# A change to a kernel

A Trainium2 kernel in raw Bass. Each change is traced through the code before it is run; then its result is given, and at the end why.

## The inputs

From the reference program:

~~~python
kernel_name = 'mk_seq_postln_d1_jaxref_r8_d1e1ea'
~~~

The reference program's inputs, by name, type and shape:

~~~text
L0_attn_x: float32 [2, 1024, 256]
L0_attn_wq_w: float32 [256, 256]
L0_attn_wq_b: float32 [256]
L0_attn_wk_w: float32 [64, 256]
L0_attn_wk_b: float32 [64]
L0_attn_wv_w: float32 [64, 256]
L0_attn_wv_b: float32 [64]
L0_attn_cp_w: float32 [256, 256]
L0_attn_cp_b: float32 [256]
L0_ffn_gate_w: float32 [16, 256]
L0_ffn_gate_b: float32 [16]
L0_ffn_w1_shared: float32 [256, 176]
L0_ffn_w2_shared: float32 [176, 256]
L0_ffn_w3_shared: float32 [256, 176]
L0_ffn_w1_routed: float32 [16, 256, 176]
L0_ffn_w2_routed: float32 [16, 176, 256]
L0_ffn_w3_routed: float32 [16, 256, 176]
~~~

## The kernel

This version passes the check below. Parts that the changes do not touch are left out, as marked.

~~~python
from contextlib import ExitStack
import concourse.bass as bass
import numpy as np
from concourse import mybir
F32 = mybir.dt.float32
F32R = mybir.dt.float32r
BF16 = mybir.dt.bfloat16
U16 = mybir.dt.uint16
U32 = mybir.dt.uint32
ALU = mybir.AluOpType
ACT = mybir.ActivationFunctionType
AX_X = mybir.AxisListType.X
P = 128
B, T, C = 2, 1024, 256
NH, G = 16, 4
NKV = NH // G
HD = C // NH
KVW = NKV * HD
KC = C // P
TT = T // P
HALF = 512
NHALF = T // HALF
TH = HALF // P
NE, HID, TOPK = 16, 176, 4
HALL = (NE + 1) * HID
NCH = -(-HALL // P)
NCR = NE * HID // P
LAST = HALL - (NCH - 1) * P
EPS = 1e-5
NEG = -1e30
I32 = mybir.dt.int32
GROUPS = B * T // HALF
PROBROWS = 3 * NE
PAIRS = ((0, 0), (0, 1), (0, 2), (1, 0), (1, 1), (2, 0))
ROWS = len(PAIRS) * HD
MROWS = 2
QROWS = ROWS + MROWS
NSLOT = 3
NPROB = 3
assert NHALF * NKV == TT
NREST = 4
WLOADS, WLOADS1, WLOADS2 = 7, 3, 4
NT = B * TT
NX = NE + 1
KA, KB, KB2 = P, HID - P, 64
REG = B * T + P
META = 3 * TOPK
ROW = C + META
NTILE = 2 * -(-(B * T * TOPK // P + NE) // 2)
NRP = NTILE // 2
NSHP = NT // 2
EARLY = NSHP - TH // 2
NPAIR = NRP + NSHP
FAR = B * T * TOPK
NXS, NYS, NSEL, AHEAD = 3, 2, 6, 3
HEADGROUPS = [(b, q, g) for b in range(B) for q in range(NHALF) for g in range(NKV)]
NK = len(HEADGROUPS)
def max_units(q):
    if q:
        return [(i, (h,), (i + 1) * P, 2 * HALF) for i in range(TH, TT) for h in range(G)]
    units = [(0, (0, 1, 2, 3), P, P), (1, (0, 1, 2, 3), 2 * P, 2 * P)]
    for i in (2, 3):
        units += [(i, (0, 1), (i + 1) * P, HALF), (i, (2, 3), (i + 1) * P, HALF)]
    return units
def exp_steps(q):
    return [(j, max(0, P * (j - TH * q)), j >= TH * q) for j in range(TH * (q + 1))]
def first_items(b):
    items = [("xT", b, k, 0) for k in range(KC)] + [("proj", b, 0, 0), ("proj", b, 1, 0)]
    items += [("xT", b, k, 1) for k in range(KC)]
    if b == 0:
        items = [("wT", 0), ("wT", 1)] + items + [("wT", 2)]
    return items + [("v", b), ("proj", b, 2, 0)]
def later_items(b):
    return [("proj", b, m, 1) for m in range(KC + 1)] + ([("wT", 3)] if b == 0 else [])
def rows_items(b, q):
    items = []
    for s in range(TH + 3):
        for lag, name in ((0, "yT"), (1, "cp"), (2, "ln"), (3, "x1T")):
            if 0 <= s - lag < TH:
                items.append((name, b, q * TH + s - lag))
    return items + [("gate", b, q), ("route", b, q), ("rank", b, q)]
S_KINDS = ("proj", "v", "smax", "mrow", "norm", "cp", "gate", "rank", "list")
T_KINDS = ("wT", "xT", "st", "yT", "x1T")
STEPS = [(k, n) for k, (_, q, _) in enumerate(HEADGROUPS) for n in range(len(exp_steps(q)))]
STEP_NO = {s: n for n, s in enumerate(STEPS)}
HOP = 0.2
LAND = 2.3
# ... lines 88 to 101 left out
    if kind in ("st", "pv"):
# ... lines 103 to 107 left out
def plan(pace=1.0, lead=4):
    seq, done = [], {}
    clock = {"pe": 8.0, "act": 8.0, "dve": 10.0, "sp": 8.0, "pool": 8.0}
    rings = {"T": [], "S": []}
    def ready(item):
        kind = item[0]
# ... lines 114 to 178 left out
        if kind in S_KINDS and len(rings["S"]) >= 2:
            at_ = max(at_, rings["S"][-2])
        if kind in T_KINDS and len(rings["T"]) >= 3:
# ... lines 182 to 187 left out
        kind = item[0]
        if kind in ("split", "evac"):
# ... lines 190 to 194 left out
        if kind in ("kload", "qload"):
# ... lines 196 to 198 left out
        kind = item[0]
# ... lines 200 to 208 left out
        if kind in T_KINDS:
            rings["T"].append(end + HOP)
        if kind in S_KINDS:
# ... lines 212 to 219 left out
        elif kind in ("kload", "qload"):
# ... lines 221 to 225 left out
        elif kind in ("ln", "gate"):
# ... lines 227 to 254 left out
    while any(streams):
        best = None
        for rank, stream in enumerate(streams):
# ... lines 258 to 268 left out
            key = (wait if wait > 0.05 else 0.0, rank)
            if best is None or key < best[0]:
                best = (key, stream)
        item = best[1].pop(0)
        put(item)
    return seq
def weight_units():
    first = [("wA", 3 * c, min(3 * c + 3, NX)) for c in range(6)]
    loads = {k: [first[k]] for k in range(6)}
    loads[8] = [("wU", 0), ("wU", 1)]
    loads[9] = [("wU", 2), ("wU", 3), ("wB", 0, 3)]
    loads[10] = [("wU", 4), ("wB", 3, 6), ("wB", 6, 9)]
    loads[11] = [("wU", 5), ("wB", 9, 12)]
    loads[12] = [("wU", 6), ("wB", 12, 15)]
    loads[13] = [("wU", 7), ("wU", 8), ("wB", 15, NX)]
    loads[14] = [("wU", 9)]
    return loads
def with_weights(seq):
    out, waiting, scatters, since = [], [], [], 0
    loads = weight_units()
    for item in seq:
# ... lines 290 to 297 left out
        if item[0] == "rank":
            scatters += [("scat",) + item[1:] + (n,) for n in range(TH * TOPK)]
            since = 0
        if scatters and since % 6 == 5:
            out.append(scatters.pop(0))
    return out + [("wsplit",) + u for u in waiting] + scatters
LASTU = [("wU", s) for s in range(10, NX)]
def rows_steps():
    b, q = B - 1, NHALF - 1
    steps = []
    for s in range(TH + 3):
        steps.append([(name, b, q * TH + s - lag) for lag, name in ((0, "yT"), (1, "cp"), (2, "ln"), (3, "x1T"))
                      if 0 <= s - lag < TH])
    steps += [[("gate", b, q)], [("route", b, q)], [("rank", b, q)], [("list",)]]
    return steps
SEQ = with_weights(plan())
STEPS_LATE = rows_steps()
LATE = [item for step in STEPS_LATE for item in step]
FIRST = [item for step in STEPS_LATE[:-3] for item in step]
SLOTS = {(-2, 1): STEPS_LATE[-3], (-1, 1): STEPS_LATE[-2], (0, 1): STEPS_LATE[-1]}
def late(i, second):
    return SLOTS.get((i, second), [])
def count(*kinds):
    return {item: n + 1 for n, item in enumerate(i for i in SEQ + LATE if i[0] in kinds)}
S_NO, T_NO = count(*S_KINDS), count(*T_KINDS)
BEFORE_LATE = {"S": sum(i[0] in S_KINDS for i in SEQ), "T": sum(i[0] in T_KINDS for i in SEQ)}
PV_NO, EVAC_NO = count("pv"), count("evac")
PROJ_NO, CP_NO, LN_NO = count("proj"), count("cp"), count("ln")
SEL_NO = {item: n + 1 for n, item in enumerate(
    i for i in SEQ if i[0] == "st" and i[3] == G - 1 and exp_steps(HEADGROUPS[i[1]][1])[i[2]][2])}
LASTCP, LASTRANK = ("cp", B - 1, TT - 1), ("rank", B - 1, NHALF - 1)
LAST_AT = {0: LASTU[0:2], 1: LASTU[2:4], 3: LASTU[4:6], 4: LASTU[6:]}
BASE, TOP = 16512, 229344
CONSTS = 15
QAT = (1, 2, 0)
BOUNDED = "counted on the chip from 16 experts and 80 tiles"
WORDER = [i[1:] for i in SEQ if i[0] == "wsplit"]
AORDER = [u for u in WORDER if u[0] != "wB"]
BORDER = [u for u in WORDER if u[0] == "wB"]
def attention_moe(nc, x, wq_w, wq_b, wk_w, wk_b, wv_w, wv_b, cp_w, cp_b, gate_w, gate_b,
                  w1_shared, w2_shared, w3_shared, w1_routed, w2_routed, w3_routed,
                  rot_q, rot_k, expert_of, iota_e, out):
    xs_dram = nc.dram_tensor("xs_scratch", (NX * REG, ROW), F32, kind="Internal").ap()
    y4_dram = nc.dram_tensor("y4_scratch", (FAR, C), F32, kind="Internal").ap()
    ctx = ExitStack()
    with ctx:
        def sem(name):
            return ctx.enter_context(nc.semaphore(name))
        def pb(name, shape, dt=F32, stack=ctx):
            return stack.enter_context(nc.psum_tensor(name, shape, dt))
        place = [BASE]
        def sb(name, shape, dt=F32):
            width = 2 if dt is BF16 else 4
            size = -(-int(np.prod(shape[1:])) * width // 32) * 32
            t = nc.alloc_sbuf_tensor_at(name, shape, dt, offset=place[0])
            place[0] += size
            assert place[0] <= TOP, name
            return t
        ident = sb("ident", [P, P])
# ... lines 357 to 360 left out
        eps_pow = sb("eps_pow", [P, TH])
        x1row = sb("x1row", [P, NT, ROW])
        padrow = sb("padrow", [P, ROW])
        cpb_b = sb("cpb_b", [P, C])
        gwT = sb("gwT", [P, KC, NE])
# ... lines 366 to 369 left out
        one16 = sb("one16", [P, NE])
        base = sb("base", [P, NE])
        jcol = sb("jcol", [P, 1])
        j128 = sb("j128", [P, 1])
# ... lines 374 to 377 left out
        idx = sb("idx", [P, TH, 8], U32)
        hit = sb("hit", [P, TH, TOPK, NE])
        pick = sb("pick", [P, TH, NE], BF16)
        tsum = sb("tsum", [P, TH, 1])
        trec = sb("trec", [P, TH, 1])
        slotf = sb("slotf", [P, TH, NE])
        slots = sb("slots", [P, TH, TOPK])
        slotu = sb("slotu", [P, GROUPS, TH, TOPK], U32)
        nt = sb("nt", [P, 4, NE])
        er = sb("er", [P, 4])
        rep = sb("rep", [P, 2, P])
        E_b = sb("E_b", [P, NTILE])
        EI = sb("EI", [1, NTILE], I32)
        RI = sb("RI", [1, NTILE], I32)
        BI = sb("BI", [1, NE], I32)
        MX = sb("MX", [P, G, TH])
        M2 = sb("M2", [P, MROWS, G * TH], BF16)
        MT = sb("MT", [MROWS * G * TH, P], BF16)
# ... lines 396 to 398 left out
        rs1 = sb("rs1", [P, 3, 1])
        eqs = sb("eqs", [P, NSEL, 2, TOPK])
        prs = sb("prs", [P, NSEL, 2, 2, TOPK])
        dst = sb("dst", [P, NSEL, 2], U32)
        st2 = sb("st2", [P, 2, 6])
        mv2 = sb("mv2", [P, NSHP, 2, 2])
        ve2 = sb("ve2", [P, NSHP, 2])
        rs2 = sb("rs2", [P, NSHP, 2])
        sh2 = sb("sh2", [P, NSHP, 2])
        work = place[0]
        xh = sb("xh", [P, 2, 2, KC, P], F32R)
# ... lines 410 to 419 left out
        assert work_end <= place[0]
        at_wA = place[0]
        wA = sb("wA", [P, NX, 2, C], F32R)
        weights = place[0]
        wB = sb("wB", [P, NX, C], F32R)
        wU = sb("wU", [P, NX, 2, KC, 2 * HID], F32R)
        place[0] = at_wA
        wA_raw = sb("wA_raw", [P, NX, 2, C])
        wB_raw = sb("wB_raw", [P, NX, C])
        wU_raw = sb("wU_raw", [P, NX, 2, KC, 2 * HID])
        weights_end = place[0]
        xs = sb("xs", [P, NXS, 2, ROW])
        ys = sb("ys", [P, NYS, 2, C])
        moe_end = place[0]
        place[0] = weights_end - NX * 2 * KC * 2 * HID * 4 + 2 * KC * 2 * HID * 4
        y4 = sb("y4", [P, NT, TOPK, C])
        assert place[0] <= weights_end
        place[0] = weights
        wq_n = sb("wq_n", [P, KC, C])
        wk_n = sb("wk_n", [KVW, C])
        wv_n = sb("wv_n", [KVW, C])
        cp_n = sb("cp_n", [P, KC, C])
        gw_n = sb("gw_n", [NE, C])
        rq = sb("rq", [P, KC, P])
        rk = sb("rk", [KVW, KVW])
        bq_n = sb("bq_n", [P, KC])
        bk_n = sb("bk_n", [KVW, 1])
        bv_b = sb("bv_b", [P, KVW])
        wqT = sb("wqT", [P, KC, C])
        wkT = sb("wkT", [P, KC, KVW])
        wvT = sb("wvT", [P, KC, KVW])
# ... lines 451 to 455 left out
        KS = [sb("KS0", [QROWS, NKV, T], BF16)]
        V = [sb("V0", [P, TT, NKV, 2 * HD])]
# ... lines 458 to 461 left out
        QS = sb("QS", [QROWS, NSLOT, 2 * G, HALF], BF16)
# ... lines 463 to 465 left out
        O = sb("O", [P, 2, HALF])
# ... lines 467 to 532 left out
        s_xh = sem("s_xh")
        s_xl = sem("s_xl")
        s_up = sem("s_up")
        s_h1 = sem("s_h1")
        s_z = sem("s_z")
        s_tanh = sem("s_tanh")
        s_g = sem("s_g")
        s_gT = sem("s_gT")
        s_gh = sem("s_gh")
        s_gl = sem("s_gl")
        s_down = sem("s_down")
        s_y0 = sem("s_y0")
        s_y1 = sem("s_y1")
        s_eq = sem("s_eq")
        s_sel = sem("s_sel")
        s_ysc = [sem(f"s_ysc{i}") for i in range(NYS)]
        s_y4 = [sem(f"s_y4_{i}") for i in range(NSHP)]
        s_shift = sem("s_shift")
        s_st2 = sem("s_st2")
        s_var2 = sem("s_var2")
        s_rstd2 = sem("s_rstd2")
        s_norm2 = sem("s_norm2")
        s_out = sem("s_out")
        block = ctx.enter_context(nc.Block())
        x1 = x1row[:, :, 0:C]
        ID, WT, DT = slice(C, C + TOPK), slice(C + TOPK, C + 2 * TOPK), slice(C + 2 * TOPK, ROW)
        def tile_of(b, i):
            return b * TT + i
        def shared(m):
            return m < EARLY or m >= EARLY + NRP
        def shared_pair(m):
            return m if m < EARLY else m - NRP
        def weight_part(u):
            kind = u[0]
            if kind == "wA":
                return [a[:, u[1]:u[2], n, :] for a, n in ((wA, 0), (wA, 1), (wA_raw, 1))]
            return [a[:, u[1], n, :, :] for a, n in ((wU, 0), (wU, 1), (wU_raw, 1))]
        def loads_of(u):
            return {"wA": 2 if u[1] == 0 else 1, "wB": 4 if u[1] == 0 else 2, "wU": 2}[u[0]]
        @block.sync
        def _(sp):
            def xload(b, half):
                t0 = b * T + half * HALF
                i0 = b * TT + half * TH
                sp.dma_start(x1[:, i0:i0 + TH, :],
                             x[t0:t0 + HALF, :].rearrange("(i p) c -> p i c", p=P)).then_inc(s_x[b][half], 16)
            sp.dma_start(wq_n[:, :, :], wq_w.rearrange("(m p) c -> p m c", p=P)).then_inc(s_wload, 16)
# ... lines 580 to 585 left out
            def keys_part(b, half, part):
                c = slice(half * HALF, (half + 1) * HALF)
                sp.wait_ge((s_part1, s_part2, s_part3)[part], PROJ_NO[("proj", b, 0, half)])
                if (part, half) == (0, 0):
                    sp.wait_ge(s_ones, b + 1)
                for a, pair in enumerate(PAIRS):
                    if pair[1] == part:
                        sp.dma_start(KS[b][a * HD:(a + 1) * HD, :, c], kp[:, part, c]).then_inc(s_kload[b][half], 16)
            def queries_part(s, part):
                b, q, g = HEADGROUPS[2 * s]
                m = g // 2
                sp.wait_ge((s_part1, s_part2, s_part3)[part], PROJ_NO[("proj", b, 1 + m, q)])
                for a, pair in enumerate(PAIRS):
                    if pair[0] == part:
                        sp.dma_start(QS[a * HD:(a + 1) * HD, QAT[s % NSLOT], :, :],
                                     qp[:, m, part, q * HALF:(q + 1) * HALF]).then_inc(s_qload[s % NSLOT], 16)
# ... lines 602 to 636 left out
            def run(item):
# ... lines 638 to 644 left out
                elif kind == "qload":
                    s = item[1]
                    if s >= NSLOT:
                        last = 2 * (s - NSLOT) + 1
                        sp.wait_ge(s_T, T_NO[("st", last, len(exp_steps(HEADGROUPS[last][1])) - 1, G - 1)])
                    if s:
                        for part in range(3):
                            queries_part(s, part)
                    if s == 0:
                        xload(1, 0)
                        xload(1, 1)
                    if s == 1:
                        sp.wait_ge(s_const, CONSTS)
                        sp.dma_start(xs_dram[NE * REG:NE * REG + NE * P, :].rearrange("(m p) c -> p m c", p=P),
                                     padrow[:, :].unsqueeze(1).to_broadcast([P, NE, ROW])).then_inc(s_pad, 16)
                elif kind == "mrow":
                    k = item[1]
                    sp.wait_ge(s_Sfree, S_NO[item])
                    g = HEADGROUPS[k][2]
                    sp.dma_start(QS[ROWS:QROWS, QAT[(k // 2) % NSLOT], g % 2 * G:(g % 2 + 1) * G, :]
                                 .rearrange("s h (i t) -> s (h i) t", t=P), MT[:, :]).then_inc(s_mrow, 16)
                elif kind == "wload":
                    freed(item[1:])
                    load_weights(item[1:])
            for item in SEQ:
                run(item)
            sp.wait_ge(s_pv, len(PV_NO))
            for u in LASTU[0:4]:
                load_weights(u)
            sp.wait_ge(s_S, S_NO[LASTCP])
            for u in LASTU[4:]:
                load_weights(u)
            sp.wait_ge(s_bi, 1)
            for e0 in range(0, NE, 4):
# ... lines 679 to 681 left out
                for row in rows:
                    sp.dma_start(xs_dram[bass.ds(row, P), :], padrow[:, :]).then_inc(s_pad, 16)
            sp.wait_ge(s_S, S_NO[("list",)])
            sp.wait_ge(s_Sfree, S_NO[("list",)])
            for h in range(GROUPS):
                sp.wait_ge(s_scat[h], 16 * TH * TOPK)
            sp.wait_ge(s_pad, 16 * NX)
            sp.wait_ge(s_wlob, len(BORDER))
            for n in range(NRP):
                if n % 2 == 0:
                    _, rows = nc.values_load_multi_w_load_instructions(
                        RI[0:1, 2 * n:2 * n + 4], engines=(mybir.EngineType.SP,), min_val=0, max_val=NX * REG - P,
                        skip_runtime_bounds_check_because=BOUNDED)
                if n >= NXS:
                    sp.wait_ge(s_xT, EARLY + n - NXS + 1)
                    sp.wait_ge(s_sel, n - NXS + 1)
                for t in range(2):
                    sp.dma_start(xs[:, n % NXS, t, :], xs_dram[bass.ds(rows[2 * (n % 2) + t], P), :]).then_inc(s_xs[n % NXS], 16)
            sp.wait_ge(s_up, EARLY + NRP)
            for i in range(NYS):
                sp.wait_ge(s_ysc[i], 32 * ((NRP - i + NYS - 1) // NYS))
            y4_rows = y4_dram.rearrange("(i p k) c -> p i (k c)", p=P, k=TOPK)
            for n in range(NSHP):
                sp.dma_start(y4[:, 2 * n:2 * n + 2, :, :].rearrange("p i k c -> p i (k c)"),
                             y4_rows[:, 2 * n:2 * n + 2, :]).then_inc(s_y4[n], 16)
            for n in range(NSHP):
                sp.wait_ge(s_norm2, 2 * (n + 1))
                sp.dma_start(out[2 * n * P:2 * (n + 1) * P, :].rearrange("(i p) c -> p i c", p=P),
                             x1[:, 2 * n:2 * n + 2, :]).then_inc(s_out, 16)
            sp.wait_ge(s_out, 16 * NSHP)
        @block.gpsimd
        def _(pool):
            chain = [0]
            def link(ins):
                chain[0] += 1
                ins.then_inc(s_pool, 1)
                pool.wait_ge(s_pool, chain[0])
            for m in (ident, ident_b, mask_b, padrow):
                nc.gpsimd.memset(m[:, :], 0.0).then_inc(s_const, 1)
            for m in (tri_b, ones_b):
                nc.gpsimd.memset(m[:, :], 1.0).then_inc(s_const, 1)
            pool.wait_ge(s_const, 6)
            for m in (ident, ident_b):
                nc.gpsimd.affine_select(out=m[:, :], in_=m[:, :], compare_op=ALU.not_equal, fill=1.0, base=0,
                                        pattern=[[-1, P]], channel_multiplier=1).then_inc(s_const, 1)
            nc.gpsimd.affine_select(out=mask_b[:, :], in_=mask_b[:, :], compare_op=ALU.is_ge, fill=NEG, base=0,
                                    pattern=[[-1, P]], channel_multiplier=1).then_inc(s_const, 1)
            nc.gpsimd.affine_select(out=tri_b[:, :], in_=tri_b[:, :], compare_op=ALU.is_ge, fill=0.0, base=-1,
                                    pattern=[[1, P]], channel_multiplier=-1).then_inc(s_const, 1)
            nc.gpsimd.memset(eps_pow[:, :], -0.5).then_inc(s_const, 1)
            nc.gpsimd.memset(padrow[:, ID], -1.0).then_inc(s_const, 1)
            pool.dma_start(cp_n[:, :, :], cp_w.rearrange("(m p) c -> p m c", p=P)).then_inc(s_wload2, 16)
            pool.dma_start(cpb_b[:, :], cp_b.partition_broadcast(P)).then_inc(s_wload2, 16)
            pool.dma_start(gb_b[:, :], gate_b.partition_broadcast(P)).then_inc(s_wload2, 16)
            pool.dma_start(iota_b[:, :], iota_e.partition_broadcast(P)).then_inc(s_wload2, 16)
            nc.gpsimd.iota(x1row[:, :, DT], pattern=[[P * TOPK, NT], [1, TOPK]], base=-FAR, channel_multiplier=TOPK,
                           allow_small_or_imprecise_dtypes=True).then_inc(s_const, 1)
            nc.gpsimd.iota(jcol[:, :], pattern=[[0, 1]], base=0, channel_multiplier=1,
                           allow_small_or_imprecise_dtypes=True).then_inc(s_const, 1)
            nc.gpsimd.iota(j128[:, :], pattern=[[0, 1]], base=0, channel_multiplier=P,
                           allow_small_or_imprecise_dtypes=True).then_inc(s_const, 1)
            def scatter_rows(b, q, n):
                h = b * NHALF + q
                i, k = divmod(n, TOPK)
                if n == 0:
                    pool.wait_ge(s_slot, h + 1)
                    pool.wait_ge(s_const, CONSTS)
                nc.gpsimd.indirect_dma_start(
                    xs_dram, bass.IndirectOffsetOnAxis(ap=slotu[:, h, i, k:k + 1], axis=0),
                    x1row[:, tile_of(b, q * TH + i), :], None, bounds_check=NX * REG - 1,
                    oob_is_err=False).then_inc(s_scat[h], 16)
            def run(item):
                kind = item[0]
                if kind == "split":
# ... lines 756 to 758 left out
                    part = (kp if m == 0 else qp[:, m - 1, :, :])[:, :, half * HALF:(half + 1) * HALF]
                    pool.wait_ge(s_part2, n + 1)
                    nc.gpsimd.tensor_tensor(part[:, 2, :], rest[0:rows, n % NREST, :], part[:, 1, :], ALU.subtract).then_inc(s_part3, 1)
                elif kind == "norm":
                    b, i = divmod(item[1], NHALF * NKV)
                    if item[1] == 0:
                        pool.wait_ge(s_wload2, 16 * WLOADS2)
                    if i == 0:
                        pool.wait_ge(s_T, T_NO[("xT", b, KC - 1, NHALF - 1)])
                    row = x1[:, tile_of(b, i), :]
                    nc.gpsimd.tensor_tensor(row, row, cpb_b[:, :], ALU.add).then_inc(s_res, 1)
                elif item in SEL_NO:
                    _, k, n, _ = item
                    pool.wait_ge(s_Tfree, T_NO[item])
                    blk = prob[:, (PV_NO[("pv", k, n)] - 1) % NPROB, :, 0:P]
                    nc.gpsimd.affine_select(out=blk, in_=blk, compare_op=ALU.is_ge, fill=0.0, base=0,
                                            pattern=[[0, G], [1, P]], channel_multiplier=-1).then_inc(s_diag, 1)
                elif kind == "cp":
                    n = CP_NO[item] - 1
                    pool.wait_ge(s_var, n + 1)
                    nc.gpsimd.tensor_tensor(rs1[:, n % 3, :], ve1[:, n % 3, :], eps_pow[:, 0:1], ALU.pow).then_inc(s_rstd, 1)
                elif kind == "wzero":
                    pool.wait_ge(s_part3, len(PROJ_NO))
                    pool.wait_ge(s_Sfree, max(S_NO[("v", B - 1)], S_NO[("proj", B - 1, KC, 1)]))
                    nc.gpsimd.memset(wB_raw[:, :, :], 0.0).then_inc(s_wzero, 1)
                elif kind == "wsplit":
                    u = item[1:]
                    if u[0] == "wB":
                        return
                    pool.wait_ge(s_whi, WORDER.index(u) + 1)
                    hi, lo, raw = weight_part(u)
                    nc.gpsimd.tensor_tensor(lo, raw, hi.bitcast(F32), ALU.subtract).then_inc(s_wlo, 1)
                elif kind == "scat":
                    scatter_rows(*item[1:])
                elif kind == "rank" and item in LATE:
                    for n in range(TH * TOPK):
                        scatter_rows(*item[1:], n)
            for item in SEQ:
                run(item)
            pool.wait_ge(s_pv, len(PV_NO))
            nc.gpsimd.memset(w_[:, :, :], 0.0).then_inc(s_gzero, 1)
            for item in LATE:
                run(item)
            def choose(n):
                j = n % NSEL
                pool.wait_ge(s_eq, n + 1)
                if n >= NSEL:
                    pool.wait_ge(s_y1, EARLY + n - NSEL + 1)
                    pool.wait_ge(s_y0, EARLY + n - NSEL + 1)
                link(nc.gpsimd.tensor_tensor(prs[:, j, :, :, :], xs[:, n % NXS, :, C + TOPK:ROW].rearrange("p t (a k) -> p t a k", a=2),
                                             eqs[:, j, :, :].unsqueeze(2).to_broadcast([P, 2, 2, TOPK]), ALU.mult))
                for k in (2, 1):
                    link(nc.gpsimd.tensor_tensor(prs[:, j, :, :, 0:k], prs[:, j, :, :, 0:k], prs[:, j, :, :, k:2 * k], ALU.add))
                nc.gpsimd.tensor_scalar(dst[:, j, :], prs[:, j, :, 1, 0], float(FAR), None, ALU.add).then_inc(s_sel, 1)
            def send(n):
                pool.wait_ge(s_sel, n + 1)
                for t, s in enumerate((s_y0, s_y1)):
                    pool.wait_ge(s, EARLY + n + 1)
                    nc.gpsimd.indirect_dma_start(
                        y4_dram, bass.IndirectOffsetOnAxis(ap=dst[:, n % NSEL, t:t + 1], axis=0),
                        ys[:, n % NYS, t, :], None, bounds_check=FAR - 1, oob_is_err=False).then_inc(s_ysc[n % NYS], 16)
            for n in range(AHEAD):
                choose(n)
            for n in range(NRP):
                if n + AHEAD < NRP:
                    choose(n + AHEAD)
                send(n)
            for n in range(NSHP):
                pool.wait_ge(s_var2, n + 1)
                nc.gpsimd.tensor_tensor(rs2[:, n, :], ve2[:, n, :], eps_pow[:, 0:2], ALU.pow).then_inc(s_rstd2, 1)
        @block.scalar
        def _(act):
            act.dma_start(wk_n[:, :], wk_w).then_inc(s_wload, 16)
            act.dma_start(rk[:, :], rot_k).then_inc(s_wload, 16)
            act.dma_start(bk_n[:, :], wk_b.rearrange("(p a) -> p a", a=1)).then_inc(s_wload, 16)
            act.dma_start(gw_n[:, :], gate_w).then_inc(s_wload1, 16)
# ... lines 835 to 924 left out
            def split_rows(m):
                act.wait_ge(s_xT, m + 1)
                if m >= 2:
                    act.wait_ge(s_up, m - 1)
                nc.scalar.copy(xh[:, m % 2, :, :, :], psX[:, :, :, :]).then_inc(s_xh, 1)
            def first_hidden(m):
                if m:
                    act.wait_ge(s_z, m)
                    act.wait_ge(s_tanh, m)
                act.wait_ge(s_up, m + 1)
                nc.scalar.copy(h1[:, :, :], psH[:, :, 0:HID]).then_inc(s_h1, 1)
            def tanh(m):
                if m:
                    act.wait_ge(s_g, m)
                if shared(m):
                    act.wait_ge(s_h1, m + 1)
                    src = h1
                else:
                    act.wait_ge(s_z, m + 1)
                    src = z
                nc.scalar.activation(t_[:, :, :], src[:, :, :], ACT.Tanh, scale=0.5).then_inc(s_tanh, 1)
            def split_gated(m):
                act.wait_ge(s_gT, m + 1)
                if m >= 2:
                    act.wait_ge(s_down, m - 1)
                nc.scalar.copy(gh[:, m % 2, :, :, :], psG[:, :, :, :]).then_inc(s_gh, 1)
            def scaled(m):
                if shared(m):
                    return
                n = m - EARLY
                act.wait_ge(s_down, m + 1)
                act.wait_ge(s_sel, n + 1)
                if n >= NYS:
                    act.wait_ge(s_ysc[n % NYS], 32 * (n // NYS))
                nc.scalar.activation(ys[:, n % NYS, 0, :], psY[:, 0, 0:C], ACT.Identity,
                                     scale=prs[:, n % NSEL, 0, 0, 0:1]).then_inc(s_y0, 1)
            act.wait_ge(s_pv, len(PV_NO))
            for item in FIRST:
                run(item)
            for i in range(-2, NPAIR + 2):
                if i - 2 >= 0:
                    scaled(i - 2)
                if i + 2 < NPAIR:
                    split_rows(i + 2)
                if 0 <= i + 1 < NPAIR:
                    first_hidden(i + 1)
                for item in late(i, 0):
                    run(item)
                if 0 <= i < NPAIR:
# ... lines 974 to 978 left out
                for u in LAST_AT.get(i, ()):
                    act.wait_ge(s_w[u], 32)
                    hi, lo, raw = weight_part(u)
                    nc.scalar.copy(hi, raw).then_inc(s_whi2, 1)
            for n in range(NSHP):
                act.wait_ge(s_shift, n + 1)
                for t in range(2):
                    row = x1[:, 2 * n + t, :]
                    nc.scalar.activation(row, row, ACT.Identity, scale=rs2[:, n, t:t + 1],
                                         bias=sh2[:, n, t:t + 1]).then_inc(s_norm2, 1)
        @block.vector
        def _(dve):
            chain = [0]
            def link(ins):
                chain[0] += 1
                ins.then_inc(s_dve, 1)
                dve.wait_ge(s_dve, chain[0])
# ... lines 996 to 999 left out
            dve.wait_ge(s_wload2, 16 * WLOADS2)
            nc.vector.tensor_scalar(m128[:, :], iota_b[:, :], float(P), None, ALU.mult)
            nc.vector.tensor_scalar(base[:, :], iota_b[:, :], float(REG), None, ALU.mult)
            nc.vector.tensor_scalar(regb[:, :], iota_b[:, :], float(REG), None, ALU.mult)
            link(nc.vector.tensor_scalar(gb_b[:, :], gb_b[:, :], 0.5, None, ALU.add))
            def run(item):
                kind = item[0]
# ... lines 1007 to 1011 left out
                if kind == "proj":
# ... lines 1013 to 1020 left out
                    nc.vector.scalar_tensor_tensor(out=rest[0:rows, n % NREST, :], in0=ps[0:rows, 0:HALF], scalar=bias,
                                                   in1=part[:, 0, :], op0=ALU.add, op1=ALU.subtract).then_inc(s_Sfree, 1)
                elif kind == "v":
                    b = item[1]
                    nc.vector.tensor_tensor(V[b][:, :, :, 0:HD], ps[:, 0:HALF].rearrange("p (i v d) -> p i v d", i=TT, v=NKV),
                                            bv_b[:, :].rearrange("p (v d) -> p v d", v=NKV).unsqueeze(1)
                                            .to_broadcast([P, TT, NKV, HD]), ALU.add).then_inc(s_Sfree, 1)
                elif kind == "smax":
                    _, k, n = item
# ... lines 1030 to 1034 left out
                    nc.vector.tensor_reduce(out=MX[:, heads[0]:heads[-1] + 1, i - TH * q], in_=src, op=ALU.max,
                                            axis=AX_X).then_inc(s_Sfree, 1)
                    if n == len(max_units(q)) - 1:
                        dve.wait_ge(s_Sfree, S_NO[item])
# ... lines 1039 to 1047 left out
                elif kind == "norm":
# ... lines 1049 to 1057 left out
                    nc.vector.tensor_tensor(y[q][:, :, g * KVW:(g + 1) * KVW].rearrange("p i (h d) -> p i h d", h=G),
                                            ps[:, :, :, 0:HD], rc4.to_broadcast([P, TH, G, HD]), ALU.mult).then_inc(s_Sfree, 1)
                elif kind == "cp":
                    _, b, i = item
# ... lines 1062 to 1064 left out
                    dve.wait_ge(s_res, b * TT + i + 1)
                    nc.vector.tensor_tensor(r[:, n % 3, :], ps[:, 0:C], x1[:, tile_of(b, i), :], ALU.add).then_inc(s_Sfree, 1)
                    dve.wait_ge(s_Sfree, S_NO[item])
                    link(nc.vector.bn_stats(st1[:, :], r[:, n % 3, :]))
                    link(nc.vector.bn_aggr(mv1[:, n % 3, :], st1[:, :]))
                    nc.vector.tensor_scalar(ve1[:, n % 3, :], mv1[:, n % 3, 1:2], EPS, None, ALU.add).then_inc(s_var, 1)
                elif kind == "ln":
                    _, b, i = item
# ... lines 1073 to 1078 left out
                elif kind == "route":
# ... lines 1080 to 1098 left out
                    with nc.allow_low_precision("0 or 1 and their sums below 2, exact in bf16"):
                        nc.vector.tensor_reduce(out=pick[:, :, :], in_=hit[:, :, :, :].rearrange("p i k e -> p i e k"),
                                                op=ALU.add, axis=AX_X).then_inc(s_pick, 1)
                    link(nc.vector.tensor_reduce(out=tsum[:, :, 0], in_=top[:, :, 0:TOPK], op=ALU.add, axis=AX_X))
                    link(nc.vector.reciprocal(trec[:, :, :], tsum[:, :, :]))
                    nc.vector.scalar_tensor_tensor(out=x1row[:, tiles, WT], in0=top[:, :, 0:TOPK], scalar=0.5,
                                                   in1=trec[:, :, :].to_broadcast([P, TH, TOPK]), op0=ALU.mult, op1=ALU.mult)
                elif kind == "rank":
                    _, b, q = item
                    h = b * NHALF + q
                    link(nc.vector.tensor_tensor(slotf[:, :, :], ps[:, 0:TH * NE].rearrange("p (i e) -> p i e", i=TH),
                                                 base[:, :].unsqueeze(1).to_broadcast([P, TH, NE]), ALU.add))
                    nc.vector.tensor_tensor(base[:, :], ps[:, TH * NE:TH * NE + NE], base[:, :], ALU.add).then_inc(s_Sfree, 1)
                    link(nc.vector.tensor_tensor(hit[:, :, :, :], hit[:, :, :, :],
                                                 slotf[:, :, :].unsqueeze(2).to_broadcast([P, TH, TOPK, NE]), ALU.mult))
# ... lines 1114 to 1124 left out
            def tile_list():
                dve.wait_ge(s_Sfree, S_NO[LASTRANK])
                nc.vector.tensor_copy(BI[:, :], base[0:1, :]).then_inc(s_bi, 1)
                link(nc.vector.tensor_tensor(slotf[:, 0, :], base[:, :], regb[:, :], ALU.subtract))
                many = hit[:, :, :, :].rearrange("p i k m -> p (i k) m")
                link(nc.vector.tensor_tensor(many, slotf[:, 0, :].unsqueeze(2).to_broadcast([P, NE, NE]),
                                             m128[:, :].unsqueeze(1).to_broadcast([P, NE, NE]), ALU.is_gt))
                link(nc.vector.tensor_reduce(out=nt[:, 0, :], in_=many, op=ALU.add, axis=AX_X))
                link(nc.vector.tensor_tensor_scan(nt[:, 1, :], one16[:, :], nt[:, 0, :], 0.0, ALU.mult, ALU.add))
                link(nc.vector.tensor_scalar(nt[:, 2, :], nt[:, 1, :], jcol[:, 0:1], None, ALU.is_le))
                nc.vector.tensor_reduce(out=er[:, 0:1], in_=nt[:, 2, :], op=ALU.add, axis=AX_X)
                link(nc.vector.tensor_tensor(nt[:, 3, :], nt[:, 2, :], nt[:, 0, :], ALU.mult))
                link(nc.vector.tensor_reduce(out=er[:, 1:2], in_=nt[:, 3, :], op=ALU.add, axis=AX_X))
                link(nc.vector.tensor_scalar(er[:, 2:3], er[:, 1:2], -float(P), j128[:, 0:1], ALU.mult, ALU.add))
                link(nc.vector.scalar_tensor_tensor(out=er[:, 3:4], in0=er[:, 0:1], scalar=float(REG), in1=er[:, 2:3],
                                                    op0=ALU.mult, op1=ALU.add))
                nc.vector.tensor_copy(rep[:, 0, :], er[:, 0:1].to_broadcast([P, P]))
                nc.vector.tensor_copy(rep[:, 1, :], er[:, 3:4].to_broadcast([P, P])).then_inc(s_rep, 1)
            def list_out():
                dve.wait_ge(s_S, S_NO[("list",)])
                nc.vector.tensor_copy(E_b[:, :], psR[:, 0:NTILE])
                nc.vector.tensor_scalar(EI[:, :], psR[0:1, 0:NTILE], float(NE - 1), 1.0, ALU.min, ALU.add)
                nc.vector.tensor_copy(RI[:, :], psR[0:1, P:P + NTILE]).then_inc(s_Sfree, 1)
            def run_late(item):
                if item[0] == "list":
                    list_out()
                else:
                    run(item)
            for item in SEQ:
                run(item)
            def low_rows(m):
                dve.wait_ge(s_xh, m + 1)
                nc.vector.tensor_tensor(xl[:, m % 2, :, :, :], psX[:, :, :, :], xh[:, m % 2, :, :, :].bitcast(F32),
                                        ALU.subtract).then_inc(s_xl, 1)
            def product(m):
                dve.wait_ge(s_h1, m + 1)
                if m:
                    dve.wait_ge(s_g, m)
                nc.vector.tensor_tensor(z[:, :, :], h1[:, :, :], psH[:, :, HID:2 * HID], ALU.mult).then_inc(s_z, 1)
            def gated(m):
# ... lines 1165 to 1170 left out
                nc.vector.scalar_tensor_tensor(out=w_[:, :, 0:KA], in0=t_[:, :, 0:KA], scalar=1.0, in1=z[:, :, 0:KA],
                                               op0=ALU.add, op1=ALU.mult)
                for n in range(2):
                    last = nc.vector.scalar_tensor_tensor(out=w_[:, :, KA + n * KB2:KA + n * KB2 + KB], in0=t_[:, :, KA:HID],
                                                          scalar=1.0, in1=z[:, :, KA:HID], op0=ALU.add, op1=ALU.mult)
                last.then_inc(s_g, 1)
            def low_gated(m):
                dve.wait_ge(s_gh, m + 1)
                nc.vector.tensor_tensor(gl[:, m % 2, :, :, :], psG[:, :, :, :], gh[:, m % 2, :, :, :].bitcast(F32),
                                        ALU.subtract).then_inc(s_gl, 1)
            def match(n):
                dve.wait_ge(s_xs[n % NXS], 32 * (n // NXS + 1))
                if n >= NSEL:
                    dve.wait_ge(s_sel, n - NSEL + 1)
                nc.vector.tensor_tensor(eqs[:, n % NSEL, :, :], xs[:, n % NXS, :, ID],
                                        E_b[:, 2 * n:2 * n + 2].unsqueeze(2).to_broadcast([P, 2, TOPK]),
                                        ALU.is_equal).then_inc(s_eq, 1)
            def scaled(m):
                dve.wait_ge(s_down, m + 1)
                if shared(m):
                    n = shared_pair(m)
                    if n == 0 or n >= EARLY:
                        for h in range(GROUPS - 1 if n == 0 else GROUPS):
                            dve.wait_ge(s_scat[h], 16 * TH * TOPK)
                    for t, s in enumerate((s_y0, s_y1)):
                        row = x1[:, 2 * n + t, :]
                        nc.vector.scalar_tensor_tensor(out=row, in0=psY[:, t, 0:C], scalar=0.5, in1=row,
                                                       op0=ALU.mult, op1=ALU.add).then_inc(s, 1)
                    return
                n = m - EARLY
                dve.wait_ge(s_sel, n + 1)
                if n >= NYS:
                    dve.wait_ge(s_ysc[n % NYS], 32 * (n // NYS))
                nc.vector.tensor_scalar(ys[:, n % NYS, 1, :], psY[:, 1, 0:C], prs[:, n % NSEL, 1, 0, 0:1], None,
                                        ALU.mult).then_inc(s_y1, 1)
            for item in FIRST:
                run_late(item)
            for i in range(-2, NPAIR + 2):
                if 0 <= i < NPAIR:
                    gated(i)
                if i - 2 >= 0:
                    scaled(i - 2)
                if i + 2 < NPAIR:
                    low_rows(i + 2)
                    if not shared(i + 2):
                        if i + 2 == EARLY:
                            dve.wait_ge(s_Sfree, S_NO[("list",)])
                        match(i + 2 - EARLY)
                if 0 <= i + 1 < NPAIR:
                    product(i + 1)
                for item in late(i, 0):
                    run_late(item)
                if 0 <= i < NPAIR:
                    low_gated(i)
                for item in late(i, 1):
                    run_late(item)
                for u in LAST_AT.get(i, ()):
                    hi, lo, raw = weight_part(u)
                    dve.wait_ge(s_whi2, LASTU.index(u) + 1)
                    nc.vector.tensor_tensor(lo, raw, hi.bitcast(F32), ALU.subtract).then_inc(s_wlo2, 1)
            def token_sums(n):
                i = slice(2 * n, 2 * n + 2)
                dve.wait_ge(s_y4[n], 16)
                link(nc.vector.tensor_tensor(y4[:, i, 0:2, :], y4[:, i, 0:2, :], y4[:, i, 2:4, :], ALU.add))
                link(nc.vector.tensor_tensor(y4[:, i, 0, :], y4[:, i, 0, :], y4[:, i, 1, :], ALU.add))
                link(nc.vector.tensor_tensor(x1[:, i, :], x1[:, i, :], y4[:, i, 0, :], ALU.add))
                for t in range(2):
                    last = nc.vector.bn_stats(st2[:, t, :], x1[:, 2 * n + t, :])
                link(last)
                for t in range(2):
                    last = nc.vector.bn_aggr(mv2[:, n, t, :], st2[:, t, :])
                link(last)
                nc.vector.tensor_scalar(ve2[:, n, :], mv2[:, n, :, 1], EPS, None, ALU.add).then_inc(s_var2, 1)
            def shifts(n):
                dve.wait_ge(s_rstd2, n + 1)
                nc.vector.scalar_tensor_tensor(out=sh2[:, n, :], in0=mv2[:, n, :, 0], scalar=-1.0, in1=rs2[:, n, :],
                                               op0=ALU.mult, op1=ALU.mult).then_inc(s_shift, 1)
            dve.wait_ge(s_y0, NPAIR)
            dve.wait_ge(s_y1, NPAIR)
            for n in range(NSHP):
                token_sums(n)
                if n:
                    shifts(n - 1)
            shifts(NSHP - 1)
        @block.tensor
        def _(pe):
# ... lines 1257 to 1429 left out
            def rows_back(m):
                if m:
                    pe.wait_ge(s_xl, m)
                if shared(m):
                    pe.wait_ge(s_x1, NT if m >= EARLY else 2 * EARLY)
                    n = shared_pair(m)
                    src = x1row[:, 2 * n:2 * n + 2, :]
# ... lines 1437 to 1444 left out
            def expert(m, t):
                return slice(0, 1) if shared(m) else bass.ds(experts[m][t], 1)
# ... lines 1447 to 1471 left out
            def gated_back(m):
                pe.wait_ge(s_g, m + 1)
                if m:
                    pe.wait_ge(s_gl, m)
                for t in range(2):
                    for n in range(2):
                        last = nc.tensor.transpose(psG[:, t, n, :], w_[:, t, n * P:(n + 1) * P], ident[:, :])
                last.then_inc(s_gT, 1)
# ... lines 1480 to 1506 left out
_INS = ['L0_attn_x', 'L0_attn_wq_w', 'L0_attn_wq_b', 'L0_attn_wk_w', 'L0_attn_wk_b', 'L0_attn_wv_w', 'L0_attn_wv_b',
# ... lines 1508 to 1512 left out
    def rotation(heads, per, scale):
        out = np.zeros((heads * HD, per * HD), np.float32)
        for h in range(heads):
            for i in range(half):
                c, s = scale * np.cos(h * theta[i]), scale * np.sin(h * theta[i])
                even, odd = h * HD + 2 * i, h * HD + 2 * i + 1
                to_even, to_odd = 2 * i * per + h % per, (2 * i + 1) * per + h % per
                out[even, to_even], out[odd, to_even] = c, -s
                out[odd, to_odd], out[even, to_odd] = c, s
        return out
# ... lines 1523 to 1526 left out
def kernel(**inputs):
# ... lines 1528 to 1533 left out
    for name, a in [(n, _np.ascontiguousarray(inputs[n])) for n in _INS] + shape_constants():
# ... lines 1535 to 1537 left out
        args.append(nc.dram_tensor(f"in_{name}_dram", a.shape, _mybir.dt.from_np(a.dtype), kind="ExternalInput").ap())
    args.append(nc.dram_tensor("out_0_dram", (B * T, C), _mybir.dt.float32, kind="ExternalOutput").ap())
# ... lines 1540 to 1543 left out
~~~

## The check

Each version is built for the chip and then run in the instruction-level simulator with its race detector on. The run must end, and the outputs must be finite and agree with the reference within bounds. A version can fail by a data race, a semaphore race, a deadlock, NaN or inf, wrong values, a read of memory that it has not written, or a refusal by the build. The simulator fills memory that was never written with NaN and refuses most reads of bytes that still belong to an earlier tile.

## Change 1, to the kernel above

~~~diff
--- before.py
+++ after.py
@@ -51,7 +51,7 @@
 NSHP = NT // 2
 EARLY = NSHP - TH // 2
 NPAIR = NRP + NSHP
-FAR = B * T * TOPK
+FAR = B * T
 NXS, NYS, NSEL, AHEAD = 3, 2, 6, 3
 HEADGROUPS = [(b, q, g) for b in range(B) for q in range(NHALF) for g in range(NKV)]
 NK = len(HEADGROUPS)
@@ -338,7 +338,7 @@
                   w1_shared, w2_shared, w3_shared, w1_routed, w2_routed, w3_routed,
                   rot_q, rot_k, expert_of, iota_e, out):
     xs_dram = nc.dram_tensor("xs_scratch", (NX * REG, ROW), F32, kind="Internal").ap()
-    y4_dram = nc.dram_tensor("y4_scratch", (FAR, C), F32, kind="Internal").ap()
+    ya_dram = [nc.dram_tensor(f"y_sums{t}", (FAR, C), F32, kind="Internal").ap() for t in range(2)]
     ctx = ExitStack()
     with ctx:
         def sem(name):
@@ -432,7 +432,7 @@
         ys = sb("ys", [P, NYS, 2, C])
         moe_end = place[0]
         place[0] = weights_end - NX * 2 * KC * 2 * HID * 4 + 2 * KC * 2 * HID * 4
-        y4 = sb("y4", [P, NT, TOPK, C])
+        y2 = sb("y2", [P, NT, 2, C])
         assert place[0] <= weights_end
         place[0] = weights
         wq_n = sb("wq_n", [P, KC, C])
@@ -545,8 +545,9 @@
         s_y1 = sem("s_y1")
         s_eq = sem("s_eq")
         s_sel = sem("s_sel")
-        s_ysc = [sem(f"s_ysc{i}") for i in range(NYS)]
-        s_y4 = [sem(f"s_y4_{i}") for i in range(NSHP)]
+        s_zero = sem("s_zero")
+        s_sum = [sem(f"s_sum{t}") for t in range(2)]
+        s_y2 = [sem(f"s_y2_{i}") for i in range(NSHP)]
         s_shift = sem("s_shift")
         s_st2 = sem("s_st2")
         s_var2 = sem("s_var2")
@@ -657,6 +658,9 @@
                         sp.wait_ge(s_const, CONSTS)
                         sp.dma_start(xs_dram[NE * REG:NE * REG + NE * P, :].rearrange("(m p) c -> p m c", p=P),
                                      padrow[:, :].unsqueeze(1).to_broadcast([P, NE, ROW])).then_inc(s_pad, 16)
+                    for t in range(2):
+                        sp.dma_start(ya_dram[t].rearrange("(i p) c -> p i c", p=P),
+                                     padrow[:, 0:C].unsqueeze(1).to_broadcast([P, NT, C])).then_inc(s_zero, 16)
                 elif kind == "mrow":
                     k = item[1]
                     sp.wait_ge(s_Sfree, S_NO[item])
@@ -698,12 +702,12 @@
                 for t in range(2):
                     sp.dma_start(xs[:, n % NXS, t, :], xs_dram[bass.ds(rows[2 * (n % 2) + t], P), :]).then_inc(s_xs[n % NXS], 16)
             sp.wait_ge(s_up, EARLY + NRP)
-            for i in range(NYS):
-                sp.wait_ge(s_ysc[i], 32 * ((NRP - i + NYS - 1) // NYS))
-            y4_rows = y4_dram.rearrange("(i p k) c -> p i (k c)", p=P, k=TOPK)
+            for t in range(2):
+                sp.wait_ge(s_sum[t], 16 * NRP)
             for n in range(NSHP):
-                sp.dma_start(y4[:, 2 * n:2 * n + 2, :, :].rearrange("p i k c -> p i (k c)"),
-                             y4_rows[:, 2 * n:2 * n + 2, :]).then_inc(s_y4[n], 16)
+                for t in range(2):
+                    sp.dma_start(y2[:, 2 * n:2 * n + 2, t, :],
+                                 ya_dram[t][2 * n * P:2 * (n + 1) * P, :].rearrange("(i p) c -> p i c", p=P)).then_inc(s_y2[n], 16)
             for n in range(NSHP):
                 sp.wait_ge(s_norm2, 2 * (n + 1))
                 sp.dma_start(out[2 * n * P:2 * (n + 1) * P, :].rearrange("(i p) c -> p i c", p=P),
@@ -734,7 +738,7 @@
             pool.dma_start(cpb_b[:, :], cp_b.partition_broadcast(P)).then_inc(s_wload2, 16)
             pool.dma_start(gb_b[:, :], gate_b.partition_broadcast(P)).then_inc(s_wload2, 16)
             pool.dma_start(iota_b[:, :], iota_e.partition_broadcast(P)).then_inc(s_wload2, 16)
-            nc.gpsimd.iota(x1row[:, :, DT], pattern=[[P * TOPK, NT], [1, TOPK]], base=-FAR, channel_multiplier=TOPK,
+            nc.gpsimd.iota(x1row[:, :, DT], pattern=[[P, NT], [0, TOPK]], base=-FAR, channel_multiplier=1,
                            allow_small_or_imprecise_dtypes=True).then_inc(s_const, 1)
             nc.gpsimd.iota(jcol[:, :], pattern=[[0, 1]], base=0, channel_multiplier=1,
                            allow_small_or_imprecise_dtypes=True).then_inc(s_const, 1)
@@ -814,9 +818,14 @@
                 pool.wait_ge(s_sel, n + 1)
                 for t, s in enumerate((s_y0, s_y1)):
                     pool.wait_ge(s, EARLY + n + 1)
+                    if n:
+                        pool.wait_ge(s_sum[t], 16 * n)
+                    else:
+                        pool.wait_ge(s_zero, 32)
                     nc.gpsimd.indirect_dma_start(
-                        y4_dram, bass.IndirectOffsetOnAxis(ap=dst[:, n % NSEL, t:t + 1], axis=0),
-                        ys[:, n % NYS, t, :], None, bounds_check=FAR - 1, oob_is_err=False).then_inc(s_ysc[n % NYS], 16)
+                        ya_dram[t], bass.IndirectOffsetOnAxis(ap=dst[:, n % NSEL, t:t + 1], axis=0),
+                        ys[:, n % NYS, t, :], None, bounds_check=FAR - 1, oob_is_err=False,
+                        compute_op=ALU.add).then_inc(s_sum[t], 16)
             for n in range(AHEAD):
                 choose(n)
             for n in range(NRP):
@@ -955,7 +964,7 @@
                 act.wait_ge(s_down, m + 1)
                 act.wait_ge(s_sel, n + 1)
                 if n >= NYS:
-                    act.wait_ge(s_ysc[n % NYS], 32 * (n // NYS))
+                    act.wait_ge(s_sum[0], 16 * (n - NYS + 1))
                 nc.scalar.activation(ys[:, n % NYS, 0, :], psY[:, 0, 0:C], ACT.Identity,
                                      scale=prs[:, n % NSEL, 0, 0, 0:1]).then_inc(s_y0, 1)
             act.wait_ge(s_pv, len(PV_NO))
@@ -1200,7 +1209,7 @@
                 n = m - EARLY
                 dve.wait_ge(s_sel, n + 1)
                 if n >= NYS:
-                    dve.wait_ge(s_ysc[n % NYS], 32 * (n // NYS))
+                    dve.wait_ge(s_sum[1], 16 * (n - NYS + 1))
                 nc.vector.tensor_scalar(ys[:, n % NYS, 1, :], psY[:, 1, 0:C], prs[:, n % NSEL, 1, 0, 0:1], None,
                                         ALU.mult).then_inc(s_y1, 1)
             for item in FIRST:
@@ -1230,10 +1239,9 @@
                     nc.vector.tensor_tensor(lo, raw, hi.bitcast(F32), ALU.subtract).then_inc(s_wlo2, 1)
             def token_sums(n):
                 i = slice(2 * n, 2 * n + 2)
-                dve.wait_ge(s_y4[n], 16)
-                link(nc.vector.tensor_tensor(y4[:, i, 0:2, :], y4[:, i, 0:2, :], y4[:, i, 2:4, :], ALU.add))
-                link(nc.vector.tensor_tensor(y4[:, i, 0, :], y4[:, i, 0, :], y4[:, i, 1, :], ALU.add))
-                link(nc.vector.tensor_tensor(x1[:, i, :], x1[:, i, :], y4[:, i, 0, :], ALU.add))
+                dve.wait_ge(s_y2[n], 32)
+                link(nc.vector.tensor_tensor(y2[:, i, 0, :], y2[:, i, 0, :], y2[:, i, 1, :], ALU.add))
+                link(nc.vector.tensor_tensor(x1[:, i, :], x1[:, i, :], y2[:, i, 0, :], ALU.add))
                 for t in range(2):
                     last = nc.vector.bn_stats(st2[:, t, :], x1[:, 2 * n + t, :])
                 link(last)
~~~

### Trace

1. The diff, hunk by hunk.
- `FAR` goes from 8192 to `B * T` = 2048. It sizes the scratch, the iota base, the offset added to `dst` and `bounds_check`.
- `y4_dram` is replaced by two DRAM tensors `ya_dram[t]`, each (2048, 256) fp32.
- SBUF `y4` [P, 16, 4, 256] becomes `y2` [P, 16, 2, 256] at the same offset.
- `s_ysc` and `s_y4` are replaced by `s_zero`, `s_sum[0..1]` and `s_y2[0..7]`.
- In the SP `qload` branch, two broadcast DMAs copy `padrow[:, 0:C]` into `ya_dram[t]`, each adding 16 to `s_zero`.
- The SP tail waits `s_sum[t] >= 16 * NRP`, then issues two loads per pair into `y2` on `s_y2[n]`.
- The iota for `DT` now gives the token number minus `FAR`, the same for all four k.
- `send(n)` waits `s_zero >= 32` (n = 0) or `s_sum[t] >= 16n`, then scatters with `compute_op=ALU.add`.
- ACT `scaled` waits on `s_sum[0]`; DVE `scaled` waits on `s_sum[1]`.
- `token_sums` waits `s_y2[n] >= 32` and does two adds.

2. How often do the zeroing DMAs run? The new `for t in range(2):` has 20 spaces of indentation, the same as `if s == 1:`. The body of that `if` (`sp.wait_ge(s_const, CONSTS)` and the pad DMA) has 24. The loop is therefore outside `if s == 1` and runs for every `qload` item. `NK` = 2·2·4 = 16, and `queries_part` reads `HEADGROUPS[2 * s]`, so s runs 0..7. The lines that build the `qload` items are left out. The printed branches `s == 0`, `s == 1` and `s >= NSLOT` show that several such items exist. With 8 items there are 16 DMAs, and `s_zero` ends at 256 while the consumer asks for 32.

3. Trip s = 0: is the read of `padrow` ordered after its writer? The writer is Pool's first loop, `nc.gpsimd.memset(m[:, :], 0.0).then_inc(s_const, 1)` over `(ident, ident_b, mask_b, padrow)`. At s = 0 SP skips `if s >= NSLOT`, skips `if s:`, issues the two `xload`s, skips `if s == 1` and issues the zeroing DMAs with no `s_const` wait in this branch. An indirect order could still exist. `keys_part` waits on `s_part1..3`, and `s_part3` is raised by Pool's `split`, which comes after Pool's `pool.wait_ge(s_const, 6)`. If SP runs `keys_part` or `queries_part(0, ·)` before `qload` 0, the memset is complete. The `if s:` guard suggests that the s = 0 queries are loaded elsewhere, but the `kload` branch (lines 638 to 644) is left out. This place stays undecided. The later `memset(padrow[:, ID], -1.0)` covers columns 256..259, outside `0:C`.

4. Trip s = 1 and later: are the repeated writes ordered? At s = 0 SP issues one DMA that writes all 2048 rows of `ya_dram[0]` and one for `ya_dram[1]`. At s = 1 SP waits on `s_part*` in `queries_part`, waits on `s_const`, and issues both writes again over the same bytes. The only completion signal of the s = 0 DMAs is `s_zero`. The name is new, so the left-out lines cannot wait on it, and the only wait is Pool's `pool.wait_ge(s_zero, 32)` in `send(0)`, long after all of `SEQ`.

Could another DMA's semaphore stand in? The Trainium skill, DMA: Bandwidth & Descriptors, states that a later descriptor may finish its write before an earlier one, and that placing two DMAs on one queue does not order them. It also notes that a semaphore write lands after earlier writes of that same SDMA engine. That covers only the engines a later DMA uses and is no wait on this DMA's own completion, which is the ordering the page gives a kernel author. Even granting it, SP would have to learn of such a completion before trip s = 1, and its printed waits there are on compute semaphores. So two DMA writes to the same DRAM bytes stand with nothing between them at s = 0/1, and the same overwrite is issued again at 1/2, up to 6/7. Both write 0.0, so the values are unharmed, but the pair is a write-after-write race present on every schedule.

5. `pool.wait_ge(s_zero, 32)`. Sixteen DMAs increment `s_zero`, and none waits for another. By itself the value 32 can be made of partial counts of several DMAs, and it says nothing about the s = 7 pair. The first accumulate into `ya_dram[t]` is not tied to the last zeroing by this wait. Pool reaches `send(0)` only after `s_pv >= len(PV_NO)` and `LATE`, so this wait is met well after step 4.

6. Indices. The pattern `[[P, NT], [0, TOPK]]` with `channel_multiplier=1` and `base=-2048` gives `p + 128·i − 2048`. `choose` multiplies by `eqs`, sums over k and adds 2048.
- Tile 0, p = 5 gives row 5; tile 15, p = 127 gives row 2047, inside `FAR - 1`.
- A pad row has ID −1, so `eqs` is 0, the sum is 0, `dst` = 2048 > 2047, and the row is dropped.
- One scatter carries one tile of one expert, and a token meets an expert once, so indices within a DMA are unique, as the same skill page requires.
- The reload `(i p) c -> p i c` on rows `2nP..2(n+1)P` matches token = 128·i + p.

7. Accumulate chain. `NTILE` = 2·ceil((64 + 16)/2) = 80, so `NRP` = 40. `send(1)` waits `s_sum[t] >= 16`, and `send(39)` waits 624. One DMA per semaphore is in flight at a time, and the final value 640 equals `16 * NRP`. The two t write different tensors. The accumulate is issued from GpSimd, the engine that supports it, in fp32 on both sides.

8. Reuse of `ys`. ACT at n = 2 rewrites `ys[:, 0, 0, :]` after `s_sum[0] >= 16`, which is `send(0)` for t = 0; at n = 39 it waits 16·38 = 608, which is `send(37)` in slot 1. DVE mirrors this on `s_sum[1]`. `send(0)` needs only `scaled` for n = 0 and `choose(0..3)`, as before, so no cycle appears. `dst` slot reuse at `choose(6)` follows `send(2)`'s wait `s_sum >= 32`, which covers `send(0)` on both t.

9. `y2` and the tail. `y2` takes 16·2·256·4 = 32768 bytes, half of `y4`, and `sp.wait_ge(s_up, EARLY + NRP)` is kept. Each `s_y2[n]` gets two DMAs into disjoint halves, and 32 is the full count. The semaphore total grows by one.

10. Weighing. The tail, indices and accumulate chain are sound. The fault is the indentation of the zeroing loop. The repeated full overwrite of `ya_dram[t]` at the second `qload` is certain and comes early. The `padrow` read at s = 0 is possible and would be a race of the same kind. The `s_zero` wait comes later. The forecast is that the run stops on a data race at the zeroing DMAs.

Verdict before the run: it fails with a data race (chance of passing: 5 in 100).

### Result

The version failed with a data race.

~~~text
RaceCondition: Single-core race (core 0)
WRITE(y_sums0) without proper synchronization with prior op WRITE(y_sums0) that updates s_zero to 16, but this WRITE only waited on s_zero >= 0. Both are SDMA packets (numbered per (queue, engine) ring, over the whole run, in the order their producers registered them): prior is packets on HWDGE queue of SP (qSPDynamicHW) engines 0,1,2,3,4,5,6,7,8,9,10,11,12,13,14,15 (#21 on engine 0); current is packets on HWDGE queue of SP (qSPDynamicHW) engines 0,1,2,3,4,5,6,7,8,9,10,11,12,13,14,15 (#30 on engine 0): same ring (engine 0), but no packet from #21 up to (not including) #30 carries DMB or WB, an [cut]
Prior Instruction I-183 :  SP DMACopy out=[dt.float32@y_sums0_set:[[256, 128], [32768, 16], [1, 256]]] in=[dt.float32@padrow_56_set:[[268, 128], [0, 16], [1, 256]]] queue=qSPDynamicHW mode=Copy oob_is_err=True cce_op=AluOpType.bypass single_packet=False ant_dge_precooked=True  update:S[s_zero]+=16
Current Instruction I-196 :  SP DMACopy out=[dt.float32@y_sums0_set:[[256, 128], [32768, 16], [1, 256]]] in=[dt.float32@padrow_56_set:[[268, 128], [0, 16], [1, 256]]] queue=qSPDynamicHW mode=Copy oob_is_err=True cce_op=AluOpType.bypass single_packet=False ant_dge_precooked=True  update:S[s_zero]+=16
~~~

## Trying a fix

Step 4 of the trace found this fault: I-183 and I-196 both write all of `y_sums0`, packets #21 and #30 on engine 0, and the second waited only for `s_zero >= 0`. Moving the loop under `if s == 1` leaves one zeroing per tensor, after `s_const`.

~~~diff
--- before.py
+++ after.py
@@ -659,7 +659,7 @@
                         sp.dma_start(xs_dram[NE * REG:NE * REG + NE * P, :].rearrange("(m p) c -> p m c", p=P),
                                      padrow[:, :].unsqueeze(1).to_broadcast([P, NE, ROW])).then_inc(s_pad, 16)
-                    for t in range(2):
-                        sp.dma_start(ya_dram[t].rearrange("(i p) c -> p i c", p=P),
-                                     padrow[:, 0:C].unsqueeze(1).to_broadcast([P, NT, C])).then_inc(s_zero, 16)
+                        for t in range(2):
+                            sp.dma_start(ya_dram[t].rearrange("(i p) c -> p i c", p=P),
+                                         padrow[:, 0:C].unsqueeze(1).to_broadcast([P, NT, C])).then_inc(s_zero, 16)
                 elif kind == "mrow":
                     k = item[1]
~~~

Each `ya_dram[t]` is now zeroed once, after `s_const` reaches `CONSTS`, so `padrow` is ready. Two increments of 16 make exactly the 32 that `send(0)` awaits, and every later accumulate follows on Pool. No space or semaphore is added. The remaining risk is a fault hidden so far in the accumulating scatters, the reloads or left-out lines; the printed counts of 16 * `NRP` and 32 agree, so a pass is likely. Chance of passing: 85 in 100.

The patched version passed the check.

The pass confirms that one zeroing per tensor under `if s == 1:` ends the reported race, and that nothing behind it fails the check; the patched version was not run on a chip. The patch cures the fault: it takes away the repeated writes, keeps the accumulating scatters and adds no wait. It gives up the zeroing at every s other than 1, so also the one at s = 0, ahead of the `s_const` wait. That `s == 1` occurs once is likely but not shown: the lines building the `qload` items are left out.

## Why change 1 failed

The deciding rule is in the Trainium skill, DMA: Bandwidth & Descriptors: one queue does not order the writes of two DMAs; a wait on the first one's completion semaphore does. Before the change the scratch had no zeroing: each of its rows was the target of one scattered row, and the pad DMA beside the new lines stood under `if s == 1:`.

On a chip (not run) the reported pair is harmless, since both DMAs copy the zeros of `padrow[:, 0:C]`. The accumulates likely follow the last zeroing too: `send(0)` depends through `s_sel` and `s_eq` on `s_xs[0]` reaching 32. Those 128-partition loads use all 16 engines, and that page says each engine's increment lands after its earlier writes.

The trace in hindsight. The forecast was right. Steps 2 and 4 decide the case, and both hold on the fault itself.

One slip in step 8: "`send(0)` needs only `scaled` for n = 0 and `choose(0..3)`" omits its wait for `s_zero` to reach 32; no cycle follows from it.

Step 2's 8 items, 16 DMAs and 256 rest on left-out lines, as does step 4's "up to 6/7"; the message shows one pair. Step 3 stayed open on left-out lines. The detector did not object to I-183's read of `padrow`, so that read is likely ordered, and the patched version puts it behind `s_const`. Step 5's surplus of increments on `s_zero` is absent from the patched version, whose pass also supports steps 6 to 9 in the simulator.

To carry over. When a one-time DMA is added inside a branch of a per-item dispatcher such as `run(item)`, check which `if` its indentation places it under and count how often it is issued. Compare that count times 16 with the value its consumer waits for. Where it is issued more than once on the same bytes, look also for something that orders each issue after the completion of the one before, such as a wait on that one's semaphore.
